# A change to a kernel

A Trainium2 kernel in raw Bass. Each change is traced through the code before it is run; then its result is given, and at the end why.

## The inputs

From the reference program:

~~~python
kernel_name = 'mk_seq_preln_d1_jaxref_r4_9157f5'
~~~

The reference program's inputs, by name, type and shape:

~~~text
L0_attn_hidden_states: float32 [2, 1024, 512]
L0_attn_residual: float32 [2, 512, 512]
L0_attn_W_in: float32 [512, 2368]
L0_attn_conv_w: float32 [1280, 4]
L0_attn_conv_b: float32 [1280]
L0_attn_A_log: float32 [64]
L0_attn_D: float32 [64]
L0_attn_dt_bias: float32 [64]
L0_attn_norm_w: float32 [1024]
L0_attn_W_out: float32 [1024, 512]
L0_attn_mup_vector: float32 [2368]
L0_ffn_gate_w: float32 [1408, 512]
L0_ffn_up_w: float32 [1408, 512]
L0_ffn_down_w: float32 [512, 1408]
L0_ffn_gate_s: float32 [1408]
L0_ffn_up_s: float32 [1408]
L0_ffn_down_s: float32 [512]
~~~

## The kernel

This version passes the check below. Parts that the changes do not touch are left out, as marked.

~~~python
import concourse.bass as bass
from concourse import mybir
from contextlib import ExitStack
import numpy as np
F32 = mybir.dt.float32
F32R = mybir.dt.float32r
I32 = mybir.dt.int32
I16 = mybir.dt.int16
ACT = mybir.ActivationFunctionType
ALU = mybir.AluOpType
P = 128
BATCH, LEN, HID = 2, 1024, 512
D_SSM, STATE, HEADS, TAPS = 1024, 128, 64, 4
HEAD = D_SSM // HEADS
INTER = 1408
EPS = 1e-5
BLOCKS = LEN // P
TOK = BATCH * P
KT = HID // P
ZT = D_SSM // P
CT = ZT + 2
PT = ZT + CT + 1
COLS = PT * P
Q = 64
STEPS = P // Q
GROUPS = 4
GH = HEADS // GROUPS
RING = GROUPS
# ... lines 29 to 32 left out
AHEAD = 1
LOGN = 12
FOLDS = (ZT // 2, ZT // 4, ZT // 8)
C_MUP, C_CW, C_CB, C_D, C_NW, C_DTB, C_ALOG = 0, PT, PT + 4 * CT, PT + 5 * CT, PT + 5 * CT + ZT, PT + 5 * CT + 2 * ZT, PT + 5 * CT + 2 * ZT + 1
C_N = C_ALOG + 1
MT = INTER // P
# ... lines 39 to 60 stand in the diff
        with ExitStack() as place:
            self.cin = sb(place, "cin", [P, CT, STEPS * BATCH, Q + TAPS - 1])
        self.xn_hi = sb(ctx, "x1n_hi", [P, KT, BT], F32R)
        sb(ctx, "past_cin", [P, CT * STEPS * BATCH * (Q + TAPS - 1) - KT * BT])
        with ExitStack() as place:
# ... lines 66 to 75 stand in the diff
        self.x_in, self.scales_in = sem("x1_in"), sem("scales_in")
# ... lines 77 to 93 stand in the diff
        def sem(name):
# ... lines 95 to 110 stand in the diff
        xin = sb("xin", [P, BATCH, HID])
        xres = hand.res
# ... lines 113 to 126 left out
        def pb(name, banks=1):
            return ctx.enter_context(nc.psum_tensor(name, [P, 512 * banks], F32))
        ps_proj = [pb("ps_proj0"), pb("ps_proj1")]
        ps_tok, ps_out = pb("ps_tok"), pb("ps_out")
        ps_x, ps_y = pb("ps_x", 2), pb("ps_y", 2)
# ... lines 132 to 137 left out
        zeroed, filled = sem("zeroed"), sem("filled")
# ... lines 139 to 141 left out
        cum_out, whole_out, whole_in = sem("cum_out"), sem("whole_out"), sem("whole_in")
        x1_out = hand.x1_out
        stats_made, stats_seen, moments_made, eps_added, rstd_made = (
            sem("stats_made"), sem("stats_seen"), sem("moments_made"), sem("eps_added"), sem("rstd_made"))
        xn_made, xn_turned, xn_hi_made, xn_split = sem("xn_made"), sem("xn_turned"), sem("xn_hi_made"), sem("xn_split")
# ... lines 147 to 154 left out
        xpad_made, xw_made, carry_made, carry_scaled, carry_added = (
            sem("xpad_made"), sem("xw_made"), sem("carry_made"), sem("carry_scaled"), sem("carry_added"))
        diffed, clamped, faded, mixed, ring_free = sem("diffed"), sem("clamped"), sem("faded"), sem("mixed"), sem("ring_free")
        update_made, state_faded, state_made = sem("update_made"), sem("state_faded"), sem("state_made")
        skip_made, y_made, gate_made, g_hi_made, g_split, squared, sq_folded = (
# ... lines 160 to 166 stand in the diff
        w_in_t = w_in.rearrange("(k p) n -> p k n", p=P)
        w_out_t = w_out.rearrange("(k p) n -> p k n", p=P)
# ... lines 169 to 185 left out
        def piece(n):
            if n < EVENTS:
                tiles = event_tiles(n)
                cols = slice(tiles[0] * P, (tiles[-1] + 1) * P)
# ... lines 190 to 198 left out
        def col(at):
            return consts[:, at:at + 1]
        def half(b):
# ... lines 202 to 207 stand in the diff
            sp.dma_start(xin[:], x_by_block[0]).then_inc(x_in, 16)
            sp.dma_start(consts[:], packed).then_inc(consts_in, 16)
            for n in range(PIECES):
                raw = piece(n)[2]
# ... lines 212 to 215 left out
                elif n < EVENTS:
                    at = event_tiles(n)[0] * P
# ... lines 218 to 221 left out
            def store_cum(i):
                sp.wait_ge(cum_made, i + 1)
                for j in range(STEPS):
                    sp.dma_start(cum_dram[bass.ds(i, 1), j, :, :].rearrange("a r t -> (a r) t"),
                                 dts[:, CUM, half(j)]).then_inc(cum_out, 16)
            def store_whole(i):
                sp.wait_ge(step_decayed, i + 1)
                sp.dma_start(whole_dram[bass.ds(i, 1), :, :].rearrange("a r j -> r (a j)"), step_decay[:]).then_inc(whole_out, 16)
            def load_whole(i, first):
                sp.wait_ge(whole_out, 16 * i + 16)
                if not first:
                    sp.wait_ge(state_faded, STEPS * i - 1)
                sp.dma_start(whole[:].rearrange("p r j -> p (r j)"),
                             whole_dram[bass.ds(i, 1), :, :].rearrange("a r j -> a (r j)").to_broadcast([P, BATCH * HEADS * STEPS])).then_inc(whole_in, 16)
            def load_cums(i, j, g, opening=False):
                if not opening:
                    sp.wait_ge(ring_free, GROUPS * (STEPS * i + j - 1) + g + 1)
                for b in range(BATCH):
                    src = cum_dram[bass.ds(i, 1), j, b * HEADS + g * GH:b * HEADS + (g + 1) * GH, :].rearrange("a h t -> a (h t)")
                    sp.dma_start(ring[half(b), g, :, :].rearrange(flat),
                                 src.to_broadcast([Q, GH * Q])).then_inc(ring_in[g], 16)
            def load_res(i, j, first):
                if first:
                    sp.wait_ge(lo_made, PIECES)
                else:
                    sp.wait_ge(x1_out[j], 32 * i)
                for b in range(BATCH):
                    sp.dma_start(xres[half(b), j, :],
                                 x_by_step[bass.ds(STEPS * i + j, 1), b, :, :].rearrange("a t h -> (a t) h")).then_inc(xres_in[j], 16)
            def store_x1(i, j):
                sp.wait_ge(x1_made, STEPS * i + j + 1)
                for b in range(BATCH):
                    sp.dma_start(x1_by_step[STEPS * i + j, b, :, :], xres[half(b), j, :]).then_inc(x1_out[j], 16)
# ... lines 255 to 280 stand in the diff
            sp.wait_ge(lo_made, LANDED_RING)
            sp.wait_ge(cum_out, 32)
            for g in range(GROUPS):
                load_cums(0, 0, g, opening=True)
            load_whole(0, True)
            body(0, True, False)
            for i in range(1, BLOCKS - 1):
                body(i, False, False)
# ... lines 289 to 306 stand in the diff
            pool.memset(chain[:], 1.0).then_inc(zeroed, 1)
            pool.memset(cin[:, :, 0:BATCH, 0:TAPS - 1], 0.0).then_inc(zeroed, 1)
            pool.memset(ones[:], 1.0).then_inc(zeroed, 1)
            pool.memset(eps[:], EPS).then_inc(zeroed, 1)
            pool.memset(hand.minus_half[:], -0.5).then_inc(hand.zeroed, 1)
            pool.memset(hand.eps[:], EPS).then_inc(hand.zeroed, 1)
            pool.wait_ge(zeroed, 7)
            pool.affine_select(out=eye[:], in_=eye[:], compare_op=ALU.not_equal, fill=1.0, base=0,
                               pattern=[[-1, P]], channel_multiplier=1).then_inc(filled, 1)
# ... lines 316 to 391 left out
            pool.wait_ge(hand.zeroed, 2)
            pool.wait_ge(hand.moments_made, TT)
            pool.tensor_tensor(hand.spread[:], hand.moments[:, :, 1], hand.eps[:], ALU.add).then_inc(hand.eps_added, 1)
            pool.wait_ge(hand.eps_added, 1)
# ... lines 396 to 401 stand in the diff
            act.activation(neg_a[:], col(C_ALOG), ACT.Exp).then_inc(a_made, 1)
            def weight_hi(n):
                act.wait_ge(raw_in[n], 32 if n == 0 else 16)
                hi, lo, raw = piece(n)
# ... lines 406 to 499 left out
            def square(c):
                act.wait_ge(g_split, c + 1)
                act.wait_ge(ss_made, c)
                if c == 0:
                    act.wait_ge(lo_made, LANDED_SQ)
                act.activation(sq[:].rearrange("p m (b t) -> p m b t", b=BATCH), ps_y_by_tile, ACT.Square).then_inc(squared, 1)
            def mean_square(c, j):
# ... lines 507 to 516 stand in the diff
                    evacuate(i, 6)
# ... lines 518 to 616 left out
            for i in range(1, BLOCKS - 1):
# ... lines 618 to 633 stand in the diff
                dve.wait_ge(hi_made, n + 1)
                hi, lo, raw = piece(n)
                if n < EVENTS:
                    dve.tensor_tensor(lo, raw, hi, ALU.subtract).then_inc(lo_made, 1)
# ... lines 638 to 742 left out
            def gate_lo(c):
                dve.wait_ge(g_hi_made, c + 1)
                dve.tensor_tensor(g_lo[:].rearrange("p m (b t) -> p m b t", b=BATCH), ps_y_by_tile,
                                  g_hi[:].rearrange("p m (b t) -> p m b t", b=BATCH), ALU.subtract).then_inc(g_split, 1)
            def make_x1(c):
                i, j = divmod(c, STEPS)
                dve.wait_ge(out_made, c + 1)
                dve.wait_ge(rs_made, c + 1)
                dve.wait_ge(xres_in[j], 32 * i + 32)
                dve.scalar_tensor_tensor(xres[:, j, :], ps_out[:], rs[:, j:j + 1], xres[:, j, :],
                                         ALU.mult, ALU.add).then_inc(x1_made, 1)
            def body(i, first, last):
# ... lines 755 to 760 stand in the diff
                    weight_lo(9)
                else:
                    make_x1(c - 2)
# ... lines 764 to 780 left out
                if first:
                    for n in range(EVENTS + 2, PIECES):
# ... lines 783 to 803 stand in the diff
                mask_cb(c)
                make_xpad(i, 1)
                if not first:
                    make_x1(c - 2)
# ... lines 808 to 821 left out
                conv_taps(i + 1, CONV_ORDER[8:10])
# ... lines 823 to 843 stand in the diff
                    dve.bn_stats(hand.stats[:, t, :], hand.xin[:, t, :]).then_inc(hand.stats_made, 1)
                dve.wait_ge(hand.stats_made, TT)
                dve.sem_inc(hand.stats_seen, 1)
                for t in range(TT):
                    dve.bn_aggr(hand.moments[:, t, :], hand.stats[:, t, :]).then_inc(hand.moments_made, 1)
            def mlp_normalise():
                dve.wait_ge(hand.rstd_made, 1)
                for t in range(TT):
                    dve.tensor_scalar(hand.xin[:, t, :], hand.xin[:, t, :], hand.moments[:, t, 0:1], hand.rstd[:, t:t + 1],
                                      ALU.subtract, ALU.mult).then_inc(hand.xn_made, 1)
            def mlp_norm_lo(t):
# ... lines 855 to 860 stand in the diff
            weight_lo(1)
# ... lines 862 to 880 left out
            dve.wait_ge(zeroed, 8)
            body(0, True, False)
# ... lines 883 to 897 stand in the diff
                pe.wait_ge(xn_made, 2 * j + b + 1)
                if not opening:
                    pe.wait_ge(evacuated, EVENTS * j - 1 + b)
                for k in range(KT):
                    made = pe.transpose(ps_proj[b][:, k * P:(k + 1) * P], xin[:, b, k * P:(k + 1) * P], eye[:])
                made.then_inc(xn_turned, 1)
            def project(j, e, halves=(0, 1)):
                tiles = event_tiles(e)
                for h in halves[:len(tiles)]:
# ... lines 907 to 912 left out
                    cols = slice(m * P, (m + 1) * P)
# ... lines 914 to 967 left out
            def group(c, g):
                pe.wait_ge(mixed, GROUPS * c + g + 1)
                for q in range(2):
                    for n in range(GH // 8):
                        for pair in range(4):
                            h = 8 * n + 2 * pair + q
                            for b in range(BATCH):
                                at = b * 512 + (2 * g + n) * Q
                                made = pe.matmul(ps_y[32 * pair:32 * pair + 32, at:at + Q], xpad[half(b), g * GH + h, :],
                                                 ring[half(b), g, h, :], start=(c == g == n == q == 0), stop=(q == 1), skip_group_check=True)
                made.then_inc(ring_free, 1)
# ... lines 979 to 1000 left out
            def sum_squares(c):
                pe.wait_ge(sq_folded, len(FOLDS) * (c + 1))
                pe.wait_ge(mixed, min(GROUPS * (c + 2), GROUPS * STEPS * BLOCKS))
                if c % STEPS == 1 and c < STEPS * BLOCKS - 1:
                    pe.wait_ge(tokd_kept, c + 3)
                pe.matmul(ps_ss, sq[:, 0, :], ones[:], start=True, stop=True).then_inc(ss_made, 1)
            FIRST_HALF, SECOND_HALF = range(0, ZT // 2), range(ZT // 2, ZT)
            def body(i, first, last):
# ... lines 1009 to 1043 left out
                    project(i + 1, 2)
                carry(i, 1)
# ... lines 1046 to 1051 stand in the diff
                group(c, 1)
                if not last:
# ... lines 1054 to 1092 left out
            project_out(c, FIRST_HALF)
            mlp_turn(2)
# ... lines 1095 to 1135 stand in the diff
                sp.sem_inc(free, AHEAD)
            for j in range(STEPS):
                sp.wait_ge(x1_out[j], 32 * BLOCKS)
            sp.wait_ge(turned, TT)
            load_x(1)
            def body(j, first, last):
# ... lines 1142 to 1148 left out
                        store(j, t - 1)
                store(j, TT - 1)
# ... lines 1151 to 1171 stand in the diff
                pool.wait_ge(eps_added, j + 1)
                pool.tensor_tensor(rstd[:], spread[:], minus_half[:], ALU.pow).then_inc(rstd_made, 1)
            def body(j, first, last):
                if not (first or last):
                    norm_scale(j + 1)
                for t in range(TT):
# ... lines 1178 to 1202 stand in the diff
                    act.wait_ge(gu_made, n + 1)
                    if m >= 2:
# ... lines 1205 to 1227 stand in the diff
                    dve.bn_stats(stats[:, t, :], xin[:, t, :]).then_inc(stats_made, 1)
                dve.wait_ge(stats_made, TT * j + TT)
                dve.sem_inc(stats_seen, 1)
                for t in range(TT):
                    dve.bn_aggr(moments[:, t, :], stats[:, t, :]).then_inc(moments_made, 1)
            def normalise(j):
                dve.wait_ge(rstd_made, j + 1)
                for t in range(TT):
                    dve.tensor_scalar(xin[:, t, :], xin[:, t, :], moments[:, t, 0:1], rstd[:, t:t + 1],
# ... lines 1237 to 1276 stand in the diff
                        norm(j + 1)
                    if m == 5 and not last:
                        normalise(j + 1)
                dve.wait_ge(h_split, MT * j + MT)
                scale_down(j, 0)
                scale_down(j, 1)
                if not last:
                    for t in range(TT):
# ... lines 1285 to 1298 stand in the diff
                    pe.wait_ge(split, TT * j + t - 1)
                for k in range(KT):
                    made = pe.transpose(ps_t[t % 2][:, k * P:(k + 1) * P], xin[:, t, k * P:(k + 1) * P], eye[:])
                made.then_inc(turned, 1)
# ... lines 1303 to 1309 stand in the diff
                if t >= 2:
                    pe.wait_ge(down_scaled, AHEAD + TT * j + t - 1)
                else:
                    pe.wait_ge(down_scaled, AHEAD + TT * j)
                for m in range(MT):
# ... lines 1315 to 1324 stand in the diff
                    if m >= 2:
# ... lines 1326 to 1335 stand in the diff
                down(j, 1, exact)
                if not last:
                    for t in range(TT):
                        turn(j + 1, t)
# ... lines 1340 to 1363 stand in the diff
    a = {name: np.ascontiguousarray(v) for name, v in inputs.items()}
    A, M = "L0_attn_", "L0_ffn_"
    def by_tile(v, width=P):
        return v.reshape(-1, width).T
# ... lines 1368 to 1370 left out
    mixer_consts = np.concatenate([
# ... lines 1372 to 1375 left out
    mlp_scales = np.concatenate([by_tile(a[M + "gate_s"]), by_tile(a[M + "up_s"])], axis=1)
    arrays = {
# ... lines 1378 to 1381 left out
    arrays = {name: np.ascontiguousarray(v) for name, v in arrays.items()}
    nc = bacc.Bacc("TRN2", target_bir_lowering=False, num_devices=1, dynamic_dma_scratch_size=2048)
    d = {name: nc.dram_tensor(name, v.shape, mybir.dt.from_np(v.dtype), kind="ExternalInput").ap() for name, v in arrays.items()}
    out = nc.dram_tensor("out", (BATCH, LEN, HID), F32, kind="ExternalOutput").ap()
# ... lines 1386 to 1394 stand in the diff
~~~

## The check

Each version is built for the chip and then run in the instruction-level simulator with its race detector on. The run must end, and the outputs must be finite and agree with the reference within bounds. A version can fail by a data race, a semaphore race, a deadlock, NaN or inf, wrong values, a read of memory that it has not written, or a refusal by the build. The simulator fills memory that was never written with NaN and refuses most reads of bytes that still belong to an earlier tile.

## Change 1, to the kernel above

~~~diff
--- before.py
+++ after.py
@@ -39,22 +39,24 @@
 BT = 512
 NB = BATCH * LEN // BT
 TT = BT // P
-LOW_PARTS = 12
+LOW_W = 1024
+LOW_EACH = -(-HID * INTER // (P * LOW_W))
+LOW_PARTS = 3 * LOW_EACH
 def log1p_coefficients():
     k = np.arange(LOGN)
     nodes = 0.5 + 0.5 * np.cos(np.pi * (2 * k + 1) / (2 * LOGN))
     cheb = np.polynomial.chebyshev.Chebyshev.fit(nodes, np.log1p(nodes) / nodes, LOGN - 1, domain=[0, 1])
     return [float(c) for c in cheb.convert(kind=np.polynomial.Polynomial, domain=[-1, 1], window=[-1, 1]).coef]
 class Handover:
-    def __init__(self, nc, ctx, x1_dram, gate_w, up_w, down_w):
+    def __init__(self, nc, ctx, x1_dram, gate_w, up_w, down_w, gate_c, up_c, down_c):
         def sb(ctx, name, shape, dt=F32):
             return ctx.enter_context(nc.sbuf_tensor(name, shape, dt))
         def sem(name):
             return ctx.enter_context(nc.semaphore(name))
         with ExitStack() as place:
             self.win_hi, self.win_lo = (sb(place, name, [P, KT, COLS], F32R) for name in ("win_hi", "win_lo"))
-        self.wg, self.wu = sb(ctx, "wg", [P, KT, INTER]), sb(ctx, "wu", [P, KT, INTER])
-        self.wd = sb(ctx, "wd", [P, MT, HID])
+        self.wg, self.wu = sb(ctx, "wg", [P, KT, INTER], F32R), sb(ctx, "wu", [P, KT, INTER], F32R)
+        self.wd = sb(ctx, "wd", [P, MT, HID], F32R)
         self.xin = sb(ctx, "x1_in_sb", [P, TT, HID])
         self.scale_d = sb(ctx, "scale_d", [P, HID])
         assert 2 * KT * COLS == 2 * KT * INTER + MT * HID + TT * HID + HID
@@ -66,10 +68,24 @@
             self.mixer_xn = [sb(place, name, [P, KT, TOK], F32R) for name in ("xn_hi", "xn_lo")]
         self.xn_lo = sb(ctx, "x1n_lo", [P, KT, BT], F32R)
         assert 2 * KT * TOK == KT * BT
+        with ExitStack() as place:
+            self.ring, self.state = sb(place, "ring", [P, RING, GH, Q]), sb(place, "state", [P, BATCH, D_SSM])
+        self.h_hi = sb(ctx, "h_hi", [P, MT, BT], F32R)
+        sb(ctx, "past_state", [P, RING * GH * Q + BATCH * D_SSM - MT * BT])
+        with ExitStack() as place:
+            self.xpad, self.sz = sb(place, "xpad", [P, HEADS, 2 * HEAD]), sb(place, "sz", [P, ZT, BATCH, P])
+            self.rows, self.xw = sb(place, "rows", [P, D_SSM]), sb(place, "xw", [P, D_SSM])
+        self.h_lo = sb(ctx, "h_lo", [P, MT, BT], F32R)
+        sb(ctx, "past_xw", [P, 2 * HEADS * HEAD + ZT * BATCH * P + 2 * D_SSM - MT * BT])
+        with ExitStack() as place:
+            self.cx = sb(place, "cx", [P, CT, STEPS * BATCH, Q])
+        self.silu_g, self.hidden = sb(ctx, "silu_g", [P, 2, BT]), sb(ctx, "hidden", [P, 2, BT])
+        sb(ctx, "past_cx", [P, CT * STEPS * BATCH * Q - 4 * BT])
+        self.eye = sb(ctx, "eye", [P, P])
         self.res = sb(ctx, "res", [P, 2, HID])
         self.scales = sb(ctx, "scales", [P, 2 * MT])
-        self.low_max, self.low_all = sb(ctx, "low_max", [P, LOW_PARTS]), sb(ctx, "low_all", [P, 2])
-        self.low_row, self.low_any = sb(ctx, "low_row", [1, 2, P]), sb(ctx, "low_any", [1, 2])
+        self.low_max, self.low_all = sb(ctx, "low_max", [P, LOW_PARTS]), sb(ctx, "low_all", [P, 1])
+        self.low_row, self.low_any = sb(ctx, "low_row", [1, P]), sb(ctx, "low_any", [1, 1])
         self.stats, self.moments = sb(ctx, "stats2", [P, TT, 6]), sb(ctx, "moments2", [P, TT, 2])
         self.spread, self.rstd = sb(ctx, "spread2", [P, TT]), sb(ctx, "rstd2", [P, TT])
         self.minus_half, self.eps = sb(ctx, "minus_half2", [P, TT]), sb(ctx, "eps2", [P, TT])
@@ -77,17 +93,25 @@
         self.gate_in, self.up_in, self.down_in = sem("gate_in"), sem("up_in"), sem("down_in")
         self.low_max_made, self.low_all_made, self.low_in, self.low_any_made = (
             sem("low_max_made"), sem("low_all_made"), sem("low_in"), sem("low_any_made"))
+        self.low_rows_in, self.low_xin_in, self.weights_kept = sem("low_rows_in"), sem("low_xin_in"), sem("weights_kept")
         self.x1_out = [sem(f"x1_out{j}") for j in range(STEPS)]
+        self.x1_made = sem("x1_made")
         self.zeroed = sem("zeroed2")
         self.stats_made, self.stats_seen, self.moments_made, self.eps_added, self.rstd_made = (
             sem("stats2_made"), sem("stats2_seen"), sem("moments2_made"), sem("eps2_added"), sem("rstd2_made"))
         self.xn_made, self.turned, self.xhi_made, self.split = (
             sem("x1n_made"), sem("x1n_turned"), sem("x1n_hi_made"), sem("x1n_split"))
         self.x1_by_block = x1_dram.rearrange("b l h -> (b l) h").rearrange("(j t p) h -> j p t h", t=TT, p=P)
-        self.gate_t, self.up_t = gate_w.rearrange("(k p) n -> p k n", p=P), up_w.rearrange("(k p) n -> p k n", p=P)
-        self.down_t = down_w.rearrange("(m p) n -> p m n", p=P)
+        self.flat_weights = [w.rearrange("r n -> (r n)").rearrange("(p n) -> p n", p=P) for w in (gate_w, up_w, down_w)]
+        self.flat_copies = [w.rearrange("r n -> (r n)").rearrange("(p n) -> p n", p=P) for w in (gate_c, up_c, down_c)]
+        self.gate_t, self.up_t, self.down_t = (
+            w.bitcast(F32R).rearrange("(k p) n -> p k n", p=P) for w in (gate_c, up_c, down_c))
         self.down_parts = [slice(3 * n, min(3 * n + 3, MT)) for n in range(4)]
-def mixer_phase(nc, x, w_in, w_out, packed, cum_dram, whole_dram, x1_dram, mlp_packed, down_s, hand):
+    def low_part(self, n):
+        w, at = n // LOW_EACH, n % LOW_EACH * LOW_W
+        width = min(LOW_W, HID * INTER // P - at)
+        return self.flat_weights[w][:, at:at + width], width
+def mixer_phase(nc, x, w_in, w_out, packed, cum_dram, whole_dram, x1_dram, mlp_packed, down_s, hand, second):
     with ExitStack() as ctx:
         def sb(name, shape, dt=F32):
             return ctx.enter_context(nc.sbuf_tensor(name, shape, dt))
@@ -95,16 +119,10 @@
             return ctx.enter_context(nc.semaphore(name))
         win_hi, win_lo = hand.win_hi, hand.win_lo
         wout_hi, wout_lo = sb("wout_hi", [P, ZT, HID], F32R), sb("wout_lo", [P, ZT, HID], F32R)
-        ring = sb("ring", [P, RING, GH, Q])
-        eye = sb("eye", [P, P])
+        ring, state, xpad, sz, rows, xw, cx = hand.ring, hand.state, hand.xpad, hand.sz, hand.rows, hand.xw, hand.cx
+        eye = hand.eye
         cin = hand.cin
-        cx = sb("cx", [P, CT, STEPS * BATCH, Q])
-        sz = sb("sz", [P, ZT, BATCH, P])
         xn_hi, xn_lo = hand.mixer_xn
-        xpad = sb("xpad", [P, HEADS, 2 * HEAD])
-        rows = sb("rows", [P, D_SSM])
-        xw = sb("xw", [P, D_SSM])
-        state = sb("state", [P, BATCH, D_SSM])
         skip = sb("skip", [P, ZT, P])
         sq = sb("sq", [P, ZT, P])
         g_hi, g_lo = sb("g_hi", [P, ZT, P], F32R), sb("g_lo", [P, ZT, P], F32R)
@@ -160,7 +178,7 @@
             sem("skip_made"), sem("y_made"), sem("gate_made"), sem("g_hi_made"), sem("g_split"), sem("squared"),
             sem("sq_folded"))
         ss_made, gvar_made, gvar_eps, rs_made, out_made, x1_made = (
-            sem("ss_made"), sem("gvar_made"), sem("gvar_eps"), sem("rs_made"), sem("out_made"), sem("x1_made"))
+            sem("ss_made"), sem("gvar_made"), sem("gvar_eps"), sem("rs_made"), sem("out_made"), hand.x1_made)
         x_by_block = x.rearrange("b (i p) h -> i p b h", p=P)
         x_by_step = x.rearrange("b (c t) h -> c b t h", t=Q)
         x1_by_step = x1_dram.rearrange("b (c t) h -> c b t h", t=Q)
@@ -202,6 +220,8 @@
             return slice(b * Q, (b + 1) * Q)
         def cx_step(m, j):
             return cx[:, m, BATCH * j:BATCH * (j + 1), :].rearrange("p b t -> p (b t)")
+        mlp = second(nc, ctx, hand, ps_g=[ps_x[:, 0:BT], ps_proj[0][:]], ps_u=[ps_x[:, BT:2 * BT], ps_proj[1][:]],
+                     ps_t=[ps_tok[:], ps_out[:]], ps_o=[ps_y[:, 0:BT], ps_y[:, BT:2 * BT]])
         block = ctx.enter_context(nc.Block())
         @block.sync
         def _(sp):
@@ -255,26 +275,49 @@
             def load_x(i):
                 sp.wait_ge(xn_turned, 2 * i)
                 sp.dma_start(xin[:], x_by_block[i]).then_inc(x_in, 16)
+            def keep_weights(n):
+                w, rows_of = n // 2, slice((n % 2) * (P // 2), (n % 2 + 1) * (P // 2))
+                sp.dma_start(hand.flat_copies[w][rows_of, :], hand.flat_weights[w][rows_of, :]).then_inc(hand.weights_kept, 16)
+            def load_low_rows(n, c):
+                sp.wait_ge(carry_added, c)
+                src, width = hand.low_part(n)
+                sp.dma_start(rows[:, 0:width], src).then_inc(hand.low_rows_in, 16)
+            def load_low_xin(n, i):
+                sp.wait_ge(xn_turned, 2 * i + 4)
+                src, width = hand.low_part(n)
+                sp.dma_start(xin[:].rearrange("p b h -> p (b h)")[:, 0:width], src).then_inc(hand.low_xin_in, 16)
             def body(i, first, last):
+                looking = not first and not last
                 if not first:
                     store_x1(i - 1, 0)
                     load_res(i, 0, first)
                 for g in range(GROUPS):
+                    if looking and g == 2:
+                        load_low_rows(3 * (i - 1), STEPS * i)
+                    if looking and g == GROUPS - 1:
+                        load_low_xin(3 * (i - 1) + 1, i)
                     load_cums(i, 1, g)
+                if looking:
+                    keep_weights(i - 1)
                 if first:
                     load_res(i, 0, first)
-                else:
+                if last:
+                    return
+                if not first:
                     store_x1(i - 1, 1)
                 load_res(i, 1, first)
                 if i + 2 < BLOCKS:
+                    if looking:
+                        sp.wait_ge(hand.low_max_made, 3 * (i - 1) + 2)
                     load_x(i + 2)
-                if not last:
-                    store_cum(i + 1)
-                    store_whole(i + 1)
-                    sp.wait_ge(cum_out, 32 * i + 64)
-                    for g in range(GROUPS):
-                        load_cums(i + 1, 0, g)
-                    load_whole(i + 1, False)
+                if looking:
+                    load_low_rows(3 * (i - 1) + 2, STEPS * i + 1)
+                store_cum(i + 1)
+                store_whole(i + 1)
+                sp.wait_ge(cum_out, 32 * i + 64)
+                for g in range(GROUPS):
+                    load_cums(i + 1, 0, g)
+                load_whole(i + 1, False)
             load_x(1)
             store_cum(0)
             store_whole(0)
@@ -289,18 +332,36 @@
             body(BLOCKS - 1, False, True)
             sp.wait_ge(projected, EVENTS * BLOCKS)
             sp.dma_start(hand.xin[:], hand.x1_by_block[0]).then_inc(hand.x_in, 16)
-            for k in range(KT):
+            sp.wait_ge(hand.weights_kept, 16 * 6)
+            sp.dma_start(hand.wg[:, 0, :], hand.gate_t[:, 0, :]).then_inc(hand.gate_in, 16)
+            sp.dma_start(hand.wg[:, 1, :], hand.gate_t[:, 1, :]).then_inc(hand.gate_in, 16)
+            sp.dma_start(hand.scales[:], mlp_packed).then_inc(hand.scales_in, 16)
+            sp.dma_start(hand.scale_d[:], down_s.to_broadcast([P, HID])).then_inc(hand.scales_in, 16)
+            store_x1(BLOCKS - 2, 1)
+            load_res(BLOCKS - 1, 1, False)
+            for k in range(2, KT):
+                sp.wait_ge(hand.gate_in, 16 * (k - 1))
                 sp.dma_start(hand.wg[:, k, :], hand.gate_t[:, k, :]).then_inc(hand.gate_in, 16)
             for k in range(KT):
+                if k < 2:
+                    sp.wait_ge(hand.gate_in, 16 * (KT - 1 + k))
+                else:
+                    sp.wait_ge(hand.up_in, 16 * (k - 1))
                 sp.dma_start(hand.wu[:, k, :], hand.up_t[:, k, :]).then_inc(hand.up_in, 16)
-            sp.dma_start(hand.scales[:], mlp_packed).then_inc(hand.scales_in, 16)
-            sp.dma_start(hand.scale_d[:], down_s.to_broadcast([P, HID])).then_inc(hand.scales_in, 16)
-            for part in hand.down_parts:
+            for n, part in enumerate(hand.down_parts):
+                if n < 2:
+                    sp.wait_ge(hand.up_in, 16 * (KT - 1 + n))
+                else:
+                    sp.wait_ge(hand.down_in, 16 * (n - 1))
                 sp.dma_start(hand.wd[:, part, :], hand.down_t[:, part, :]).then_inc(hand.down_in, 16)
             sp.wait_ge(hand.low_all_made, 1)
-            sp.dma_start(hand.low_row[:, 0, :], hand.low_all[:, 0:1]).then_inc(hand.low_in, 16)
+            sp.dma_start(hand.low_row[:], hand.low_all[:]).then_inc(hand.low_in, 16)
+            store_x1(BLOCKS - 1, 0)
+            store_x1(BLOCKS - 1, 1)
+            mlp.sync(sp)
         @block.gpsimd
         def _(pool):
+            mlp.gpsimd_ahead(pool)
             pool.memset(minus_half[:], -0.5).then_inc(zeroed, 1)
             pool.memset(eye[:], 0.0).then_inc(zeroed, 1)
             pool.memset(causal[:], 1.0).then_inc(zeroed, 1)
@@ -396,6 +457,7 @@
             pool.tensor_tensor(hand.rstd[:], hand.spread[:], hand.minus_half[:], ALU.pow).then_inc(hand.rstd_made, 1)
             fold_squares(STEPS * BLOCKS - 1)
             rms_scale(STEPS * BLOCKS - 1, 1)
+            mlp.gpsimd(pool)
         @block.scalar
         def _(act):
             act.wait_ge(consts_in, 16)
@@ -507,10 +569,6 @@
                 act.wait_ge(ss_made, c + 1)
                 act.wait_ge(rs_made, c)
                 act.activation(gvar[:, j:j + 1], ps_ss, ACT.Copy, scale=1.0 / D_SSM).then_inc(gvar_made, 1)
-            def store_x1(i, j):
-                act.wait_ge(x1_made, STEPS * i + j + 1)
-                for b in range(BATCH):
-                    act.dma_start(x1_by_step[STEPS * i + j, b, :, :], xres[half(b), j, :]).then_inc(x1_out[j], 16)
             def body(i, first, last):
                 c = STEPS * i
                 if not first:
@@ -618,16 +676,17 @@
                 body(i, False, False)
             body(BLOCKS - 1, False, True)
             c = STEPS * BLOCKS - 1
-            store_x1(BLOCKS - 1, 0)
-            square(c)
             def mlp_norm_hi(t):
                 act.wait_ge(hand.turned, t + 1)
                 act.activation(hand.xn_hi[:, :, t * P:(t + 1) * P], ps_proj[t % 2][:].rearrange("p (k t) -> p k t", k=KT),
                                ACT.Copy).then_inc(hand.xhi_made, 1)
-            for t in range(TT):
-                mlp_norm_hi(t)
+            mlp_norm_hi(0)
+            mlp_norm_hi(1)
+            square(c)
+            mlp_norm_hi(2)
+            mlp_norm_hi(3)
             mean_square(c, 1)
-            store_x1(BLOCKS - 1, 1)
+            mlp.scalar(act)
         @block.vector
         def _(dve):
             def weight_lo(n):
@@ -755,6 +814,8 @@
                 c = STEPS * i
                 if not first:
                     gate_lo(c - 1)
+                if i >= 2:
+                    low_rows_max(3 * (i - 2) + 2)
                 mask_cb(c)
                 make_xpad(i, 0)
                 if first:
@@ -783,21 +844,28 @@
                         weight_lo(n)
                 make_y(c)
                 gate(i, 0)
+                if last:
+                    all_low_max()
+                elif not first:
+                    low_rows_max(3 * (i - 1))
+                    low_xin_max(3 * (i - 1) + 1)
                 c = STEPS * i + 1
                 gate_lo(c - 1)
                 if last:
-                    make_x1(c - 2)
                     mask_cb(c)
                     make_xpad(i, 1)
                     mix(c, 0)
                     scale_carry(i, 1)
+                    make_x1(c - 2)
                     for g in range(1, GROUPS):
                         mix(c, g)
+                    any_low()
                     mlp_stats()
-                    gate_low_max()
-                    mlp_normalise()
                     make_y(c)
                     gate(i, 1)
+                    mlp_normalise()
+                    gate_lo(c)
+                    make_x1(c - 1)
                     return
                 for n in range(1, 4):
                     soft(i + 1, n)
@@ -823,21 +891,24 @@
                 update_state(c, 1)
                 make_y(c)
                 gate(i, 1)
-            def low_halves_max(at, raw):
+            def low_halves_max(n, raw):
                 low = raw.bitcast(I16).rearrange("p (n half) -> p n half", half=2)[:, :, 0]
-                dve.tensor_reduce(hand.low_max[:, at:at + 1], low, mybir.AxisListType.X, ALU.max,
+                dve.tensor_reduce(hand.low_max[:, n:n + 1], low, mybir.AxisListType.X, ALU.max,
                                   apply_absolute_value=True).then_inc(hand.low_max_made, 1)
-            def gate_low_max():
-                for k in range(KT):
-                    dve.wait_ge(hand.gate_in, 16 * KT)
-                    low_halves_max(k, hand.wg[:, k, :])
-            def up_low_max():
-                for k in range(KT):
-                    dve.wait_ge(hand.up_in, 16 * KT)
-                    low_halves_max(KT + k, hand.wu[:, k, :])
-                dve.wait_ge(hand.low_max_made, 2 * KT)
-                dve.tensor_reduce(hand.low_all[:, 0:1], hand.low_max[:, 0:2 * KT], mybir.AxisListType.X, ALU.max,
+            def low_rows_max(n):
+                dve.wait_ge(hand.low_rows_in, 16 * (n // 3 + n // 3 + (n % 3 == 2) + 1))
+                low_halves_max(n, rows[:, 0:hand.low_part(n)[1]])
+            def low_xin_max(n):
+                dve.wait_ge(hand.low_xin_in, 16 * (n // 3 + 1))
+                low_halves_max(n, xin[:].rearrange("p b h -> p (b h)")[:, 0:hand.low_part(n)[1]])
+            def all_low_max():
+                dve.wait_ge(hand.low_max_made, LOW_PARTS)
+                dve.tensor_reduce(hand.low_all[:], hand.low_max[:], mybir.AxisListType.X, ALU.max,
                                   apply_absolute_value=True).then_inc(hand.low_all_made, 1)
+            def any_low():
+                dve.wait_ge(hand.low_in, 16)
+                dve.tensor_reduce(hand.low_any[:], hand.low_row[:], mybir.AxisListType.X, ALU.max,
+                                  apply_absolute_value=True).then_inc(hand.low_any_made, 1)
             def mlp_stats():
                 dve.wait_ge(hand.x_in, 16)
                 for t in range(TT):
@@ -855,6 +926,7 @@
                 dve.wait_ge(hand.xhi_made, t + 1)
                 dve.tensor_tensor(hand.xn_lo[:, :, t * P:(t + 1) * P], ps_proj[t % 2][:].rearrange("p (k t) -> p k t", k=KT),
                                   hand.xn_hi[:, :, t * P:(t + 1) * P], ALU.subtract).then_inc(hand.split, 1)
+            mlp.vector_ahead(dve)
             norm_stats(0)
             weight_lo(0)
             normalise(0)
@@ -883,15 +955,10 @@
             for i in range(1, BLOCKS - 1):
                 body(i, False, False)
             body(BLOCKS - 1, False, True)
-            gate_lo(STEPS * BLOCKS - 1)
-            make_x1(STEPS * BLOCKS - 2)
             for t in range(TT):
                 mlp_norm_lo(t)
-            up_low_max()
             make_x1(STEPS * BLOCKS - 1)
-            dve.wait_ge(hand.low_in, 16)
-            dve.tensor_reduce(hand.low_any[:, 0:1], hand.low_row[:, 0, :], mybir.AxisListType.X, ALU.max,
-                              apply_absolute_value=True).then_inc(hand.low_any_made, 1)
+            mlp.vector(dve)
         @block.tensor
         def _(pe):
             def turn_xn(j, b, opening=False):
@@ -1046,6 +1113,12 @@
                 if not last:
                     project(i + 1, 3)
                 add_carry(c)
+                if last:
+                    for g in range(GROUPS):
+                        group(c, g)
+                    project_out(c - 1)
+                    sum_squares(c - 1)
+                    return
                 group(c, 0)
                 if not last:
                     project(i + 1, 4)
@@ -1095,41 +1168,30 @@
             mlp_turn(3)
             sum_squares(c)
             project_out(c, SECOND_HALF)
-def mlp_phase(nc, out, hand):
-    with ExitStack() as ctx:
-        def sb(name, shape, dt=F32):
-            return ctx.enter_context(nc.sbuf_tensor(name, shape, dt))
+            mlp.tensor(pe)
+class Second:
+    def __init__(self, nc, ctx, out, hand, ps_g, ps_u, ps_t, ps_o):
         def sem(name):
             return ctx.enter_context(nc.semaphore(name))
         wg, wu, wd = hand.wg, hand.wu, hand.wd
-        wg_hi, wu_hi, wd_hi = sb("wg_hi", [P, KT, INTER], F32R), sb("wu_hi", [P, KT, INTER], F32R), sb("wd_hi", [P, MT, HID], F32R)
-        h_hi, h_lo = sb("h_hi", [P, MT, BT], F32R), sb("h_lo", [P, MT, BT], F32R)
-        silu_g, hidden = sb("silu_g", [P, 2, BT]), sb("hidden", [P, 2, BT])
+        h_hi, h_lo, silu_g, hidden = hand.h_hi, hand.h_lo, hand.silu_g, hand.hidden
         xn_hi, xn_lo, xin, res = hand.xn_hi, hand.xn_lo, hand.xin, hand.res
         scales, scale_d = hand.scales, hand.scale_d
-        eye = sb("eye2", [P, P])
+        eye = hand.eye
         minus_half, eps = hand.minus_half, hand.eps
         stats, moments, spread, rstd = hand.stats, hand.moments, hand.spread, hand.rstd
-        pb = [ctx.enter_context(nc.psum_tensor(f"pb{n}", [P, BT], F32)) for n in range(8)]
-        ps_g, ps_u, ps_t, ps_o = pb[0:2], pb[2:4], pb[4:6], pb[6:8]
         x_in, x1_out, scales_in = hand.x_in, hand.x1_out, hand.scales_in
-        low_row_in = sem("low_row_in")
         res_in, stored = [sem("res_in0"), sem("res_in1")], [sem("stored0"), sem("stored1")]
-        zeroed, filled = sem("zeroed3"), sem("filled2")
         stats_made, stats_seen, moments_made, eps_added, rstd_made = (
             hand.stats_made, hand.stats_seen, hand.moments_made, hand.eps_added, hand.rstd_made)
         xn_made, turned, xhi_made, split = hand.xn_made, hand.turned, hand.xhi_made, hand.split
-        up_hi_made, down_hi_made = sem("up_hi_made"), sem("down_hi_made")
         gu_made, silu_made, hidden_made, hhi_made, h_split = sem("gu_made"), sem("silu_made"), sem("hidden_made"), sem("hhi_made"), sem("h_split")
         down_made, down_scaled, out_ready = sem("down_made"), sem("down_scaled"), sem("out_ready")
         x_by_block = hand.x1_by_block
         out_by_block = out.rearrange("b l h -> (b l) h").rearrange("(j t p) h -> j p t h", t=TT, p=P)
         def t_cols(t):
             return slice(t * P, (t + 1) * P)
-        FIRST_TILES = 3
-        block = ctx.enter_context(nc.Block())
-        @block.sync
-        def _(sp):
+        def sync(sp):
             def load_x(j):
                 sp.dma_start(xin[:], x_by_block[bass.ds(j, 1)].rearrange("a p t h -> (a p) t h")).then_inc(x_in, 16)
             for free in stored:
@@ -1151,21 +1213,15 @@
             def store(j, t):
                 sp.wait_ge(out_ready, AHEAD + TT * j + t + 1)
                 sp.dma_start(out_by_block[bass.ds(j, 1), :, t, :].rearrange("a p h -> (a p) h"), res[:, t % 2, :]).then_inc(stored[t % 2], 16)
-            sp.wait_ge(hand.low_all_made, 2)
-            sp.dma_start(hand.low_row[:, 1, :], hand.low_all[:, 1:2]).then_inc(low_row_in, 16)
             body(0, True, False)
             with sp.Fori(1, NB - 1) as j:
                 body(j, False, False)
             body(NB - 1, False, True)
             for n in range(2):
                 sp.wait_ge(stored[n], AHEAD + 16 * 2 * NB)
-        @block.gpsimd
-        def _(pool):
+        def gpsimd_ahead(pool):
             pool.sem_inc(out_ready, AHEAD)
-            pool.memset(eye[:], 0.0).then_inc(zeroed, 1)
-            pool.wait_ge(zeroed, 1)
-            pool.affine_select(out=eye[:], in_=eye[:], compare_op=ALU.not_equal, fill=1.0, base=0,
-                               pattern=[[-1, P]], channel_multiplier=1).then_inc(filled, 1)
+        def gpsimd(pool):
             def norm_scale(j):
                 pool.wait_ge(moments_made, TT * j + TT)
                 pool.tensor_tensor(spread[:], moments[:, :, 1], eps[:], ALU.add).then_inc(eps_added, 1)
@@ -1178,25 +1234,15 @@
                     pool.wait_ge(down_scaled, AHEAD + TT * j + t + 1)
                     pool.wait_ge(res_in[t % 2], 16 * (2 * j + t // 2 + 1))
                     pool.tensor_tensor(res[:, t % 2, :], res[:, t % 2, :], hidden[:, t % 2, :], ALU.add).then_inc(out_ready, 1)
-            pool.wait_ge(hand.down_in, 16 * len(hand.down_parts))
-            for m in range(MT):
-                pool.tensor_copy(wd_hi[:, m, :], wd[:, m, :]).then_inc(down_hi_made, 1)
             norm_scale(1)
             body(0, True, False)
             with pool.Fori(1, NB - 1) as j:
                 body(j, False, False)
             body(NB - 1, False, True)
-        @block.scalar
-        def _(act):
-            def weights_hi(m):
-                cols = t_cols(m)
-                act.wait_ge(hand.gate_in, 16 * KT)
-                act.activation(wg_hi[:, :, cols], wg[:, :, cols], ACT.Copy).then_inc(up_hi_made, 1)
-                act.wait_ge(hand.up_in, 16 * KT)
-                act.activation(wu_hi[:, :, cols], wu[:, :, cols], ACT.Copy).then_inc(up_hi_made, 1)
+        def scalar(act):
             def norm_hi(j, t):
                 act.wait_ge(turned, TT * j + t + 1)
-                act.activation(xn_hi[:, :, t_cols(t)], ps_t[t % 2][:].rearrange("p (k t) -> p k t", k=KT), ACT.Copy).then_inc(xhi_made, 1)
+                act.activation(xn_hi[:, :, t_cols(t)], ps_t[t % 2].rearrange("p (k t) -> p k t", k=KT), ACT.Copy).then_inc(xhi_made, 1)
             def body(j, first, last):
                 for m in range(MT):
                     n = MT * j + m
@@ -1205,23 +1251,21 @@
                         act.wait_ge(hidden_made, AHEAD + n - 1)
                     else:
                         act.wait_ge(hidden_made, AHEAD + MT * j)
-                    act.activation(silu_g[:, m % 2, :], ps_g[m % 2][:], ACT.Silu, scale=scales[:, m:m + 1]).then_inc(silu_made, 1)
-                    if first and m + FIRST_TILES < MT:
-                        weights_hi(m + FIRST_TILES)
+                    act.activation(silu_g[:, m % 2, :], ps_g[m % 2], ACT.Silu, scale=scales[:, m:m + 1]).then_inc(silu_made, 1)
                     act.wait_ge(hidden_made, AHEAD + n + 1)
                     act.activation(h_hi[:, m, :], hidden[:, m % 2, :], ACT.Copy).then_inc(hhi_made, 1)
                 if not last:
                     for t in range(TT):
                         norm_hi(j + 1, t)
-            for m in range(FIRST_TILES):
-                weights_hi(m)
             act.wait_ge(scales_in, 32)
             body(0, True, False)
             with act.Fori(1, NB - 1) as j:
                 body(j, False, False)
             body(NB - 1, False, True)
-        @block.vector
-        def _(dve):
+        def vector_ahead(dve):
+            for free in (hidden_made, down_scaled):
+                dve.sem_inc(free, AHEAD)
+        def vector(dve):
             def norm(j):
                 dve.wait_ge(x_in, 16 * j + 16)
                 for t in range(TT):
@@ -1237,40 +1281,23 @@
                                       ALU.subtract, ALU.mult).then_inc(xn_made, 1)
             def norm_lo(j, t):
                 dve.wait_ge(xhi_made, TT * j + t + 1)
-                dve.tensor_tensor(xn_lo[:, :, t_cols(t)], ps_t[t % 2][:].rearrange("p (k t) -> p k t", k=KT),
+                dve.tensor_tensor(xn_lo[:, :, t_cols(t)], ps_t[t % 2].rearrange("p (k t) -> p k t", k=KT),
                                   xn_hi[:, :, t_cols(t)], ALU.subtract).then_inc(split, 1)
             def scale_down(j, t):
                 dve.wait_ge(down_made, TT * j + t + 1)
                 if t >= 2:
                     dve.wait_ge(out_ready, AHEAD + TT * j + t - 1)
-                dve.tensor_tensor(hidden[:, t % 2, :], ps_o[t % 2][:], scale_d[:], ALU.mult).then_inc(down_scaled, 1)
-            def down_low_max(n):
-                dve.wait_ge(hand.down_in, 16 * len(hand.down_parts))
-                low = wd[:, hand.down_parts[n], :].bitcast(I16).rearrange("p m (n half) -> p m n half", half=2)[:, :, :, 0]
-                dve.tensor_reduce(hand.low_max[:, 2 * KT + n:2 * KT + n + 1], low, mybir.AxisListType.XY, ALU.max,
-                                  apply_absolute_value=True).then_inc(hand.low_max_made, 1)
-            def all_low_max():
-                dve.wait_ge(hand.low_max_made, LOW_PARTS)
-                dve.tensor_reduce(hand.low_all[:, 1:2], hand.low_max[:, 2 * KT:], mybir.AxisListType.X, ALU.max,
-                                  apply_absolute_value=True).then_inc(hand.low_all_made, 1)
+                dve.tensor_tensor(hidden[:, t % 2, :], ps_o[t % 2], scale_d[:], ALU.mult).then_inc(down_scaled, 1)
             def body(j, first, last):
                 for m in range(MT):
                     n = MT * j + m
-                    if first and m == MT - 1:
-                        dve.wait_ge(low_row_in, 16)
-                        dve.tensor_reduce(hand.low_any[:, 1:2], hand.low_row[:, 1, :], mybir.AxisListType.X, ALU.max,
-                                          apply_absolute_value=True).then_inc(hand.low_any_made, 1)
                     dve.wait_ge(silu_made, n + 1)
                     if m >= 2:
                         dve.wait_ge(h_split, n - 1)
                     else:
                         dve.wait_ge(out_ready, AHEAD + TT * j)
-                    dve.scalar_tensor_tensor(hidden[:, m % 2, :], ps_u[m % 2][:], scales[:, MT + m:MT + m + 1],
+                    dve.scalar_tensor_tensor(hidden[:, m % 2, :], ps_u[m % 2], scales[:, MT + m:MT + m + 1],
                                              silu_g[:, m % 2, :], ALU.mult, ALU.mult).then_inc(hidden_made, 1)
-                    if first and m < len(hand.down_parts):
-                        down_low_max(m)
-                    if first and m == len(hand.down_parts):
-                        all_low_max()
                     dve.wait_ge(hhi_made, n + 1)
                     dve.tensor_tensor(h_lo[:, m, :], hidden[:, m % 2, :], h_hi[:, m, :], ALU.subtract).then_inc(h_split, 1)
                     if m == 2 and not last:
@@ -1285,14 +1312,11 @@
                         norm_lo(j + 1, t)
                 scale_down(j, 2)
                 scale_down(j, 3)
-            for free in (hidden_made, down_scaled):
-                dve.sem_inc(free, AHEAD)
             body(0, True, False)
             with dve.Fori(1, NB - 1) as j:
                 body(j, False, False)
             body(NB - 1, False, True)
-        @block.tensor
-        def _(pe):
+        def tensor(pe):
             def turn(j, t):
                 pe.wait_ge(xn_made, TT * j + t + 1)
                 if t >= 2:
@@ -1303,7 +1327,7 @@
             def product(out_ps, w, cols, exact):
                 for k in range(KT):
                     for x in (xn_hi, xn_lo):
-                        a, b = (w[0][:, k, cols], x[:, k, :]) if exact else (w[1][:, k, cols], x[:, k, :].bitcast(F32))
+                        a, b = (w[:, k, cols], x[:, k, :]) if exact else (w[:, k, cols].bitcast(F32), x[:, k, :].bitcast(F32))
                         made = pe.matmul(out_ps, a, b, start=(k == 0 and x is xn_hi), stop=(k == KT - 1 and x is xn_lo))
                 return made
             def down(j, t, exact):
@@ -1315,10 +1339,10 @@
                     if t == 0 and m >= MT - 2:
                         pe.wait_ge(h_split, MT * j + m + 1)
                     for h in (h_hi, h_lo):
-                        a, b = (h[:, m, t_cols(t)], wd_hi[:, m, :]) if exact else (h[:, m, t_cols(t)].bitcast(F32), wd[:, m, :])
-                        made = pe.matmul(ps_o[t % 2][:], a, b, start=(m == 0 and h is h_hi), stop=(m == MT - 1 and h is h_lo))
+                        a, b = (h[:, m, t_cols(t)], wd[:, m, :]) if exact else (h[:, m, t_cols(t)].bitcast(F32), wd[:, m, :].bitcast(F32))
+                        made = pe.matmul(ps_o[t % 2], a, b, start=(m == 0 and h is h_hi), stop=(m == MT - 1 and h is h_lo))
                 made.then_inc(down_made, 1)
-            def gate_up(j, exact, first=False):
+            def gate_up(j, exact):
                 pe.wait_ge(split, TT * j + TT)
                 for m in range(MT):
                     n = MT * j + m
@@ -1326,10 +1350,8 @@
                         pe.wait_ge(hidden_made, AHEAD + n - 1)
                     else:
                         pe.wait_ge(hidden_made, AHEAD + MT * j)
-                    if first:
-                        pe.wait_ge(up_hi_made, 2 * m + 2)
-                    product(ps_g[m % 2][:], (wg_hi, wg), t_cols(m), exact)
-                    product(ps_u[m % 2][:], (wu_hi, wu), t_cols(m), exact).then_inc(gu_made, 1)
+                    product(ps_g[m % 2], wg, t_cols(m), exact)
+                    product(ps_u[m % 2], wu, t_cols(m), exact).then_inc(gu_made, 1)
             def finish(j, last, exact):
                 pe.wait_ge(h_split, MT * j + MT - 2)
                 down(j, 0, exact)
@@ -1340,24 +1362,23 @@
                 down(j, 2, exact)
                 down(j, 3, exact)
             def rest(exact):
+                gate_up(0, exact)
+                pe.wait_ge(hand.down_in, 16 * len(hand.down_parts))
                 finish(0, False, exact)
                 with pe.Fori(1, NB - 1) as j:
                     gate_up(j, exact)
                     finish(j, False, exact)
                 gate_up(NB - 1, exact)
                 finish(NB - 1, True, exact)
-            pe.wait_ge(filled, 1)
+            pe.wait_ge(hand.gate_in, 16 * KT)
+            pe.wait_ge(hand.up_in, 16 * KT)
             pe.wait_ge(hand.low_any_made, 1)
-            with pe.If(pe.value_load(hand.low_any[:, 0:1].bitcast(I32)) == 0):
-                gate_up(0, True, True)
-            with pe.Else():
-                gate_up(0, False, True)
-            pe.wait_ge(hand.low_any_made, 2)
-            pe.wait_ge(down_hi_made, MT)
-            with pe.If(pe.value_load(hand.low_any[:, 1:2].bitcast(I32)) == 0):
+            with pe.If(pe.value_load(hand.low_any[:].bitcast(I32)) == 0):
                 rest(True)
             with pe.Else():
                 rest(False)
+        self.sync, self.gpsimd_ahead, self.gpsimd, self.scalar = sync, gpsimd_ahead, gpsimd, scalar
+        self.vector_ahead, self.vector, self.tensor = vector_ahead, vector, tensor
 def kernel(**inputs):
     import concourse.bacc as bacc
     from concourse.bass_utils import run_bass_kernel_spmd
@@ -1386,9 +1407,10 @@
     cum_dram = nc.dram_tensor("cum_dram", (BLOCKS, STEPS, BATCH * HEADS, Q), F32, kind="Internal").ap()
     whole_dram = nc.dram_tensor("whole_dram", (BLOCKS, BATCH * HEADS, STEPS), F32, kind="Internal").ap()
     x1_dram = nc.dram_tensor("x1_dram", (BATCH, LEN, HID), F32, kind="Internal").ap()
+    copies = [nc.dram_tensor(name + "_copy", arrays[name].shape, F32, kind="Internal").ap() for name in ("gate_w", "up_w", "down_w")]
     with ExitStack() as ctx:
-        hand = Handover(nc, ctx, x1_dram, d["gate_w"], d["up_w"], d["down_w"])
-        mixer_phase(nc, d["x"], d["w_in"], d["w_out"], d["mixer_consts"], cum_dram, whole_dram, x1_dram, d["mlp_scales"], d["down_s"], hand)
-        mlp_phase(nc, out, hand)
+        hand = Handover(nc, ctx, x1_dram, d["gate_w"], d["up_w"], d["down_w"], *copies)
+        mixer_phase(nc, d["x"], d["w_in"], d["w_out"], d["mixer_consts"], cum_dram, whole_dram, x1_dram, d["mlp_scales"], d["down_s"], hand,
+                    lambda nc, ctx, hand, **banks: Second(nc, ctx, out, hand, **banks))
     r = run_bass_kernel_spmd(nc, [arrays], core_ids=[0])
     return r.results[0]["out"]
~~~

### Trace

1. The diff, in order.
- `LOW_PARTS` becomes `3 * LOW_EACH`.
- `wg`, `wu` and `wd` become F32R.
- `h_hi`, `h_lo`, `silu_g` and `hidden` are laid over `ring`/`state`, `xpad`/`sz`/`rows`/`xw` and `cx`. `eye` moves to `hand`.
- New semaphores are `low_rows_in`, `low_xin_in` and `weights_kept`; `x1_made` moves to `hand`. DRAM copies are added, and the weight views read them.
- The second phase shares the mixer's block and its PSUM: `ps_x`, `ps_proj`, `ps_tok`, `ps_out`, `ps_y`.
- SP gains `keep_weights`, `load_low_rows`, `load_low_xin`, the last block's x1 stores, and throttling waits on `gate_in`, `up_in` and `down_in`.
- ACT loses its stores and reorders its tail.
- DVE takes the low maxima from `rows` and `xin`, and reorders the last block.
- PE gets a last-block branch.
- The `_hi` weight copies go, and one If remains.

2. Do the part counts close? `HID*INTER/P` = 5632, so `LOW_EACH` = 6 and `LOW_PARTS` = 18. The last part of each matrix starts at 5120 and has width 512. `looking` holds for i = 1..6, giving parts 0,1,2 up to 15,16,17. DVE takes 3(i-1) and 3(i-1)+1 in body i, and part 3(i-2)+2 at the start of body i for i = 2..7. That makes eighteen `low_max_made` increments before `all_low_max`. Copies n = 0..5 cover two halves of three matrices, matching `16 * 6`.

3. Are the `rows` counts right? Part 0 waits 16, part 2 waits 32, part 3 waits 48, part 17 waits 16*(5+5+1+1) = 192, the twelfth load. Is the next load issued only after the preceding read? The wait `carry_added >= c` ties it to DVE progress. The lines that rewrite `rows` are left out, so no fault can be rested on them.

4. Is `xin` safe? `load_low_xin` waits `xn_turned >= 2*i + 4`, so block i+1 has been transposed out. `load_x(i + 2)` first waits `low_max_made >= 3*(i-1)+2`. For i = 1 that is 2: parts 0 and 1 read. For i = 5 it is 14. At i = 6 there is no next load. The reuse is ordered by those waits.

5. Does SP deadlock in the last block? It returns after `load_cums(7, 1, g)`, then waits `projected`. `store_x1(6, 1)` needs `x1_made` 14, made by `make_x1(13)`, which now follows `scale_carry` and precedes `any_low`. `load_res(7, 1)` then waits `x1_out[1]` >= 224, the store just issued. `low_all_made` comes earlier, after `gate(7,0)`. So `any_low` waits for an SP chain that does not need later DVE work.

6. Does PE wait on DVE in a cycle? PE's last branch runs `group(15, 0..3)` after DVE's four mixes, then `project_out(14)` and `sum_squares(14)`. DVE's `make_x1(14)` comes after `gate_lo(15)`, which needs `g_hi` from y of step 15, already grouped. `mlp_normalise` precedes them, and PE's turns come after the branch. No cycle appears in the printed lines.

7. Do shared PSUM banks collide? `ps_g[1]` and `ps_u[1]` are the two `ps_proj` banks. Their last reads are `mlp_norm_lo`, and `gate_up` waits `split` >= TT. `ps_t[1]` is `ps_out`, read by `make_x1(15)` before DVE's `norm(1)` can lead to `xn_made` for block 1. `ps_y` is written by `down` only after `h_split`, long after `gate_lo(15)` and `square(15)`. These close.

8. Is `h_hi` over `ring` ordered? `group(15, g)` reads `ring` on PE. `h_hi` on ACT needs `gu_made`, which PE issues after the groups, and the matmuls complete in order. This closes.

9. Is each new DMA legal? The Trainium skill's DMA page says a cast needs GpSimd, and that a float32r destination always counts as one. The new weight loads go from an F32R view to F32R tiles on SP. Read literally this is a build risk. Both ends carry the same declared dtype, and `.bitcast(F32R)` on the source exists to equalise them, so the printed code does not settle how the builder compares. It stays as a risk.

10. Now the throttling waits. `wg[:, 0]` and `wg[:, 1]` are both issued with `.then_inc(hand.gate_in, 16)` and nothing between them waits on `gate_in`. Then for k = 2 comes `sp.wait_ge(hand.gate_in, 16 * (k - 1))`, a wait for 16 with 32 possibly arriving. Which increments meet it? Any 16 of the 32: say 9 from the first load and 7 from the second. The skill's DMA page says exactly this: two DMAs in flight on one semaphore let the value be reached before the earlier one has landed, and completion is not FIFO per issuing engine.

11. Does an intervening line order them? Between the issues and that wait stand the scales loads (on `scales_in`), `store_x1` (waits `x1_made`) and `load_res` (waits `x1_out[1]`). None waits for `gate_in`. So 16 is ambiguous. For k = 3 the wait is 32 with up to three loads issued, ambiguous again.

12. `up_in` repeats it. k = 0 waits `gate_in` 48 with four issued; k = 1 waits 64, complete. `up_in` for k = 2 waits 16 with two issued, and k = 3 waits 32 with three. `down_in` for n = 2 waits 16 with two issued. The old code took whole totals, `16 * KT`, even inside a per-k loop. The new consumers on PE also wait for full totals, so the data are sound. The ambiguity lies in the SP waits themselves.

13. Weighing. Counts, buffer reuse and bank sharing close where printed. The F32R load is a possible earlier refusal, not settled by the code. The partial-count waits are present on every schedule and are what a semaphore race check looks for, even though they guard only pacing. The forecast is a semaphore race at `gate_in` >= 16, with a real chance that the detector accepts waits that only pace the queue.

Verdict before the run: it fails with a semaphore race (chance of passing: 42 in 100).

### Result

The version was refused by the build.

~~~text
ValueError: only gpsimd can initiate dmas that cast (dtypes that differ, or float32r to float32r), but attempted to cast in_=AP(tensor=DRamTensorHandle(name='gate_w_copy', shape=VecI64([512, 1408]), dtype=dt.float32r, base_partition=0, manual_sbuf_range=None, manual_base_name=None, donated_from=None), offset=0, ap=[[1408, 128], [1, 1408]], const_val=None, runtime_checks=(), dep_tracking_offset=None) to out=AP(tensor=SBTensorHandle(name='wg', shape=VecI64([128, 4, 1408]), dtype=dt.float32r, base_partition=0, manual_sbuf_range=None, manual_base_name=None, donated_from=None), offset=0, ap=[[5632, 128], [1, 1408]], const_val=None, runtime_checks=(), dep_tracking_offset=None)
  line 1413, in kernel: mixer_phase(nc, d["x"], d["w_in"], d["w_out"], d["mixer_consts"], cum_dram, whole_dram, x1_dram, d["mlp_scales"], d["down_s"], hand,
  line 226, in mixer_phase: @block.sync
  line 336, in _: sp.dma_start(hand.wg[:, 0, :], hand.gate_t[:, 0, :]).then_inc(hand.gate_in, 16)
~~~

## Trying a fix

Step 9 found this risk and left it open. The message settles it: `gate_w_copy` and `wg` both read `dt.float32r`, and float32r to float32r counts as a cast, which `sp.dma_start(hand.wg[:, 0, :], hand.gate_t[:, 0, :])` on SP may not initiate. The loads of `wu` and `wd` share the slip, so all need F32 at both ends.

~~~diff
--- before.py
+++ after.py
@@ -106,5 +106,5 @@
         self.flat_copies = [w.rearrange("r n -> (r n)").rearrange("(p n) -> p n", p=P) for w in (gate_c, up_c, down_c)]
         self.gate_t, self.up_t, self.down_t = (
-            w.bitcast(F32R).rearrange("(k p) n -> p k n", p=P) for w in (gate_c, up_c, down_c))
+            w.rearrange("(k p) n -> p k n", p=P) for w in (gate_c, up_c, down_c))
         self.down_parts = [slice(3 * n, min(3 * n + 3, MT)) for n in range(4)]
     def low_part(self, n):
@@ -334,6 +334,6 @@
             sp.dma_start(hand.xin[:], hand.x1_by_block[0]).then_inc(hand.x_in, 16)
             sp.wait_ge(hand.weights_kept, 16 * 6)
-            sp.dma_start(hand.wg[:, 0, :], hand.gate_t[:, 0, :]).then_inc(hand.gate_in, 16)
-            sp.dma_start(hand.wg[:, 1, :], hand.gate_t[:, 1, :]).then_inc(hand.gate_in, 16)
+            sp.dma_start(hand.wg[:, 0, :].bitcast(F32), hand.gate_t[:, 0, :]).then_inc(hand.gate_in, 16)
+            sp.dma_start(hand.wg[:, 1, :].bitcast(F32), hand.gate_t[:, 1, :]).then_inc(hand.gate_in, 16)
             sp.dma_start(hand.scales[:], mlp_packed).then_inc(hand.scales_in, 16)
             sp.dma_start(hand.scale_d[:], down_s.to_broadcast([P, HID])).then_inc(hand.scales_in, 16)
@@ -342,5 +342,5 @@
             for k in range(2, KT):
                 sp.wait_ge(hand.gate_in, 16 * (k - 1))
-                sp.dma_start(hand.wg[:, k, :], hand.gate_t[:, k, :]).then_inc(hand.gate_in, 16)
+                sp.dma_start(hand.wg[:, k, :].bitcast(F32), hand.gate_t[:, k, :]).then_inc(hand.gate_in, 16)
             for k in range(KT):
                 if k < 2:
@@ -348,5 +348,5 @@
                 else:
                     sp.wait_ge(hand.up_in, 16 * (k - 1))
-                sp.dma_start(hand.wu[:, k, :], hand.up_t[:, k, :]).then_inc(hand.up_in, 16)
+                sp.dma_start(hand.wu[:, k, :].bitcast(F32), hand.up_t[:, k, :]).then_inc(hand.up_in, 16)
             for n, part in enumerate(hand.down_parts):
                 if n < 2:
@@ -354,5 +354,5 @@
                 else:
                     sp.wait_ge(hand.down_in, 16 * (n - 1))
-                sp.dma_start(hand.wd[:, part, :], hand.down_t[:, part, :]).then_inc(hand.down_in, 16)
+                sp.dma_start(hand.wd[:, part, :].bitcast(F32), hand.down_t[:, part, :]).then_inc(hand.down_in, 16)
             sp.wait_ge(hand.low_all_made, 1)
             sp.dma_start(hand.low_row[:], hand.low_all[:]).then_inc(hand.low_in, 16)
~~~

Every weight load now has F32 at both ends, so it is a plain byte copy that SP may issue, and both matmul branches keep their operands. No count or space total changes. Two risks remain: the build may want the producer of a float32r matmul operand to write float32r, and the partial waits on `gate_in`, `up_in` and `down_in` may be called semaphore races. Together they make a pass less likely than a failure. Chance of passing: 36 in 100.

The patched version failed with a semaphore race.

~~~text
SemaphoreRace: SP (I-492) waits for semaphore $102 gate_in >= 48, which can be met by SP (I-488) (incremented it to 48) and also by SP (I-490) (incremented it to 64): on hardware the wait may pass after either.
~~~

### A second try, on top of the first

The cast refusal is gone, so the first cause was right; a second fault it hid now shows, of the kind in steps 10 to 12. Before `wu[:, 0]` is loaded, SP waits for `gate_in` >= 48, `16 * (KT - 1 + k)` at k = 0. The `wg` loads for k = 2 and k = 3 (I-488 to 48, I-490 to 64) can both be in flight. The fourth is ordered after neither the wait nor the third, so either can meet it. The change's pacing waits brought this in; those on `up_in` and `down_in` leave a load uncounted too. Each wait must count every increment issued so far. Alternating two semaphores per matrix does so and keeps two loads in flight; waiting for full totals on one semaphore would leave one.

~~~diff
--- before.py
+++ after.py
@@ -91,5 +91,5 @@
         self.minus_half, self.eps = sb(ctx, "minus_half2", [P, TT]), sb(ctx, "eps2", [P, TT])
         self.x_in, self.scales_in = sem("x1_in"), sem("scales_in")
-        self.gate_in, self.up_in, self.down_in = sem("gate_in"), sem("up_in"), sem("down_in")
+        self.gate_in, self.up_in, self.down_in = ([sem(f"{name}{n}") for n in range(2)] for name in ("gate_in", "up_in", "down_in"))
         self.low_max_made, self.low_all_made, self.low_in, self.low_any_made = (
             sem("low_max_made"), sem("low_all_made"), sem("low_in"), sem("low_any_made"))
@@ -334,6 +334,6 @@
             sp.dma_start(hand.xin[:], hand.x1_by_block[0]).then_inc(hand.x_in, 16)
             sp.wait_ge(hand.weights_kept, 16 * 6)
-            sp.dma_start(hand.wg[:, 0, :].bitcast(F32), hand.gate_t[:, 0, :]).then_inc(hand.gate_in, 16)
-            sp.dma_start(hand.wg[:, 1, :].bitcast(F32), hand.gate_t[:, 1, :]).then_inc(hand.gate_in, 16)
+            sp.dma_start(hand.wg[:, 0, :].bitcast(F32), hand.gate_t[:, 0, :]).then_inc(hand.gate_in[0], 16)
+            sp.dma_start(hand.wg[:, 1, :].bitcast(F32), hand.gate_t[:, 1, :]).then_inc(hand.gate_in[1], 16)
             sp.dma_start(hand.scales[:], mlp_packed).then_inc(hand.scales_in, 16)
             sp.dma_start(hand.scale_d[:], down_s.to_broadcast([P, HID])).then_inc(hand.scales_in, 16)
@@ -341,18 +341,18 @@
             load_res(BLOCKS - 1, 1, False)
             for k in range(2, KT):
-                sp.wait_ge(hand.gate_in, 16 * (k - 1))
-                sp.dma_start(hand.wg[:, k, :].bitcast(F32), hand.gate_t[:, k, :]).then_inc(hand.gate_in, 16)
+                sp.wait_ge(hand.gate_in[k % 2], 16 * (k // 2))
+                sp.dma_start(hand.wg[:, k, :].bitcast(F32), hand.gate_t[:, k, :]).then_inc(hand.gate_in[k % 2], 16)
             for k in range(KT):
                 if k < 2:
-                    sp.wait_ge(hand.gate_in, 16 * (KT - 1 + k))
+                    sp.wait_ge(hand.gate_in[k], 16 * (KT // 2))
                 else:
-                    sp.wait_ge(hand.up_in, 16 * (k - 1))
-                sp.dma_start(hand.wu[:, k, :].bitcast(F32), hand.up_t[:, k, :]).then_inc(hand.up_in, 16)
+                    sp.wait_ge(hand.up_in[k % 2], 16 * (k // 2))
+                sp.dma_start(hand.wu[:, k, :].bitcast(F32), hand.up_t[:, k, :]).then_inc(hand.up_in[k % 2], 16)
             for n, part in enumerate(hand.down_parts):
                 if n < 2:
-                    sp.wait_ge(hand.up_in, 16 * (KT - 1 + n))
+                    sp.wait_ge(hand.up_in[n], 16 * (KT // 2))
                 else:
-                    sp.wait_ge(hand.down_in, 16 * (n - 1))
-                sp.dma_start(hand.wd[:, part, :].bitcast(F32), hand.down_t[:, part, :]).then_inc(hand.down_in, 16)
+                    sp.wait_ge(hand.down_in[n % 2], 16 * (n // 2))
+                sp.dma_start(hand.wd[:, part, :].bitcast(F32), hand.down_t[:, part, :]).then_inc(hand.down_in[n % 2], 16)
             sp.wait_ge(hand.low_all_made, 1)
             sp.dma_start(hand.low_row[:], hand.low_all[:]).then_inc(hand.low_in, 16)
@@ -1364,5 +1364,6 @@
             def rest(exact):
                 gate_up(0, exact)
-                pe.wait_ge(hand.down_in, 16 * len(hand.down_parts))
+                for n in range(2):
+                    pe.wait_ge(hand.down_in[n], 16 * (len(hand.down_parts) // 2))
                 finish(0, False, exact)
                 with pe.Fori(1, NB - 1) as j:
@@ -1371,6 +1372,7 @@
                 gate_up(NB - 1, exact)
                 finish(NB - 1, True, exact)
-            pe.wait_ge(hand.gate_in, 16 * KT)
-            pe.wait_ge(hand.up_in, 16 * KT)
+            for n in range(2):
+                pe.wait_ge(hand.gate_in[n], 16 * (KT // 2))
+                pe.wait_ge(hand.up_in[n], 16 * (KT // 2))
             pe.wait_ge(hand.low_any_made, 1)
             with pe.If(pe.value_load(hand.low_any[:].bitcast(I32)) == 0):
~~~

Each of the six semaphores gets two increments of 16, and the second is issued only after SP has waited for the first. SP and PE then wait for 32, the full total, so no wait has an uncounted increment in flight. Three more semaphores are needed, and the printed lines do not show how many are free. A later race or wrong values elsewhere in the change could still show, but a pass is somewhat more likely than not. Chance of passing: 66 in 100.

The patched version passed the check.

The pass confirms the semaphore repair on top of the cast repair. It cures the race and keeps two loads in flight; the patched version was not run on a chip. Two sentences are too wide. "Each wait must count every increment issued so far": an uncounted one is safe if ordered after the wait or the counted increments. "SP and PE then wait for 32": on `down_in`, SP waits only for 16.

## Why change 1 failed

The first rule stands in the build's message and on the Trainium skill's DMA page: a float32r destination always casts, and only GpSimd may issue a casting DMA. Before the change the SP loads filled float32 tiles, and the engines made the float32r copies.

The refusal hid a semaphore race. For a wait for at least a count, an increment it did not count is safe when it is ordered after the wait, or after the increments that it counted. At the wait for 48 the fourth `wg` load has neither order: SP issues it before that wait and without having waited for the third load to land. A DMA's packets may be spread over engines, and nothing is ordered across them. Before the change SP issued these loads with no wait between them, and the consumers waited for totals such as `16 * KT`. The pacing waits for part of a total came with the change. The second try gives each matrix two semaphores, so the next load on one is issued only after SP has seen the previous one's full count.

On a chip. The build refuses this version, so no program exists and nothing reaches a chip.

The trace in hindsight. Step 9 met the right line and quoted the right rule, then set it aside: it held that `.bitcast(F32R)` on the source "exists to equalise them" and left the builder's comparison open. The cited rule already answers this, since the float32r destination casts whatever the source's view. Step 13 then ranked a fault that the check can report only in a run above a refusal that comes before any run.

Steps 10 to 12 described the kind of the second fault, and the first try's run bore it out for one wait. The wait reported is one that step 12 names, "k = 0 waits `gate_in` 48 with four issued", and not the `gate_in` >= 16 of the forecast in step 13. SP reaches the waits for 16 and 32 earlier, and the message reports neither, so the run does not bear out what steps 10 and 11 say of those two. That the waits only pace the queue did not excuse them.

To carry over. When a change retypes a tile to float32r, check each DMA that writes it: unless it is issued from GpSimd, its destination must be viewed as float32 so that float32 data is copied without a cast, since matching float32r views still count as a cast. When a change adds a wait for part of a semaphore's total, check that each increment outside the count is ordered after the wait or after the increments that it counts.
